# A change to a kernel

A Trainium2 kernel in raw Bass. Each change is traced through the code before it is run; then its result is given, and at the end why.

## The inputs

From the reference program:

~~~python
kernel_name = 'mk_cond_resid_d4_seqx_r8_a8b869'
~~~

The reference program's inputs, by name, type and shape:

~~~text
x: float32 [8, 128, 512]
itok_Bx16_0_63: int32 [8, 16]
itok_B_207_1644: int32 [8]
condB_coeff: float32 [8]
itok_B_2_6: int32 [8]
itok_B_3_7: int32 [8]
mask_Bx4096x4096_ik1: int32 [8, 512, 512]
L0_cond_Wq: float32 [4096, 512]
L0_cond_Wk: float32 [1024, 512]
L0_cond_Wv: float32 [1024, 512]
L0_cond_Wo: float32 [512, 4096]
L0_cond_q_norm_w: float32 [128]
L0_cond_k_norm_w: float32 [128]
L0_cond_k_cache: float32 [64, 32, 8, 128]
L0_cond_v_cache: float32 [64, 32, 8, 128]
L1_cond_W: float32 [512, 512]
L1_cond_b: float32 [512]
L2_cond_W_gate: float32 [1376, 512]
L2_cond_W_up: float32 [1376, 512]
L2_cond_W_down: float32 [512, 1376]
L2_cond_A_gate: float32 [1, 16, 16, 512]
L2_cond_B_gate: float32 [1, 16, 1376, 16]
L2_cond_A_up: float32 [1, 16, 16, 512]
L2_cond_B_up: float32 [1, 16, 1376, 16]
L2_cond_A_down: float32 [1, 16, 16, 1376]
L2_cond_B_down: float32 [1, 16, 512, 16]
L3_cond_weight: float32 [8, 512, 512]
~~~

## The kernel

This version passes the check below. Parts that the changes do not touch are left out, as marked.

~~~python
from contextlib import ExitStack
import numpy as np
import concourse.bass as bass
from concourse import mybir
F32 = mybir.dt.float32
F32R = mybir.dt.float32r
BF16 = mybir.dt.bfloat16
I32 = mybir.dt.int32
U32 = mybir.dt.uint32
ALU = mybir.AluOpType
ACT = mybir.ActivationFunctionType
P = 128
B, S, DM = 8, 128, 512
DC = DM // P
D = 128
HK, G = 8, 4
# ... lines 17 to 19 left out
KEYS = L + S
# ... lines 21 to 25 left out
F = 1376
FC = -(-F // P)
FR = F - (FC - 1) * P
NFREE = 512
FN = [(n, min(NFREE, F - n)) for n in range(0, F, NFREE)]
RANK = 16
# ... lines 32 to 39 left out
def three_pass(pe, out, l_hi, l_lo, r_hi, r_lo, first, last):
    pe.matmul(out, l_hi, r_hi, start=first, stop=False)
    pe.matmul(out, l_hi, r_lo, start=False, stop=False)
    return pe.matmul(out, l_lo, r_hi, start=False, stop=last)
def wait_apart(eng, sem, count, passed):
    eng.wait_ge(sem, count)
    if not isinstance(count, int):
        eng.sem_inc(passed, 1)
def make_identity(nc, pool, ident, step):
    pool.memset(ident, 0.0).then_inc(step, 1)
# ... lines 50 to 56 stand in the diff
        def sem(name):
            return ctx.enter_context(nc.semaphore(name))
        ps = ctx.enter_context(nc.psum_tensor("at_ps", [P, 8 * NFREE], F32))
        def bank(n, cols=NFREE):
            return ps[:, n * NFREE:n * NFREE + cols]
        SCORE_PARTS = [(0, KEYS // 2), (KEYS // 2, KEYS)]
        def slot(h):
            at = 2 * (h % 2) * NFREE + NFREE - SCORE_PARTS[1][0]
# ... lines 65 to 71 stand in the diff
        wkv_raw = sb("wkv_raw", [P, 2, DM])
        wo_raw = sb("wo_raw", [P, DC, G * D])
        wqT_hi = sb("wqT_hi", [P, DC, G * D], F32R)
# ... lines 75 to 77 left out
        woT_hi = sb("woT_hi", [P, G, DM], F32R)
        woT_lo = sb("woT_lo", [P, G, DM], F32R)
# ... lines 80 to 83 left out
        mask = sb("mask", [P, B, KEYS], BF16)
# ... lines 85 to 129 left out
        x_loaded = sem("x_loaded")
        small_loaded = sem("small_loaded")
        ident_step = sem("ident_step")
# ... lines 133 to 139 left out
        xT_hi_done = sem("xT_hi_done")
        xT_done = sem("xT_done")
# ... lines 142 to 184 left out
        oT_hi_done = sem("oT_hi_done")
        oT_done = sem("oT_done")
        y_in_psum = sem("y_in_psum")
# ... lines 188 to 194 stand in the diff
            return g * (B * per) + (b * per + k)
        def following(g, b):
            return (g, b + 1) if b + 1 < B else (g + 1, 0)
# ... lines 198 to 205 left out
        def _(sp):
            sp.dma_start(xres[:], x.rearrange("b s d -> s b d")).then_inc(x_loaded, 16)
            sp.dma_start(seq_i[:], seqlens.rearrange("(o b) -> o b", o=1).broadcast_to([P, B])).then_inc(small_loaded, 16)
            sp.dma_start(table_sb, block_table.rearrange("(o b) n -> o (b n)", o=1).broadcast_to([P, B * NPP])).then_inc(small_loaded, 16)
            sp.dma_start(qw_sb, qw.rearrange("(o d) -> o d", o=1).broadcast_to([P, D])).then_inc(small_loaded, 16)
            sp.dma_start(kw_sb, kw.rearrange("(o d) -> o d", o=1).broadcast_to([P, D])).then_inc(small_loaded, 16)
            sp.dma_start(invf_sb, inv_freq.rearrange("(o d) -> o d", o=1).broadcast_to([P, HALF])).then_inc(small_loaded, 16)
            def load_qkv(g):
                sp.dma_start(wq_raw[:], wq[bass.ds(g * (G * D), G * D), :].rearrange("(e p) d -> p e d", p=P)).then_inc(wqkv_loaded, 16)
                sp.dma_start(wkv_raw[:, 0, :], wk[bass.ds(g * D, D), :]).then_inc(wqkv_loaded, 16)
                sp.dma_start(wkv_raw[:, 1, :], wv[bass.ds(g * D, D), :]).then_inc(wqkv_loaded, 16)
            def load_wo(g):
                sp.dma_start(wo_raw[:], wo[:, bass.ds(g * (G * D), G * D)].rearrange("(n p) e -> p n e", p=P)).then_inc(wo_loaded, 16)
            load_qkv(0)
            load_wo(0)
            with sp.Fori(0, HK - 1) as g:
                sp.wait_ge(wqkv_in_psum, g * QKV_GROUPS + QKV_GROUPS)
# ... lines 223 to 232 stand in the diff
            pool.wait_ge(ident_step, 2)
            pool.iota(tok_i[:], pattern=[[0, 1]], base=0, channel_multiplier=1).then_inc(iota_done, 1)
            pool.iota(key_no_i, pattern=[[1, L]], base=0, channel_multiplier=0).then_inc(iota_done, 1)
# ... lines 236 to 238 left out
            pool.memset(mask[:, :, L:KEYS], 0.0).then_inc(iota_done, 1)
# ... lines 240 to 248 left out
            def next_head(g):
                wait_apart(pool, idx_ready, upto(g, B - 1, 1, 1), pool_passed)
                pool.tensor_scalar(head_no[:], head_no[:], 1.0, None, ALU.add).then_inc(head_step, 1)
            def start_gather(g, b):
                wait_apart(pool, head_step, g + 1, pool_passed)
                indices(b).then_inc(idx_ready, 1)
                wait_apart(pool, idx_ready, upto(g, b, 1, 1), pool_passed)
            def rotate_k(g, b):
                pool.wait_ge(k_turned, upto(g, b, 1, 1))
                pool.tensor_tensor(k_rot[:, 0:HALF], u_k[:, 0:HALF], w_k[:, HALF:D], ALU.subtract)
                pool.tensor_tensor(k_rot[:, HALF:D], u_k[:, HALF:D], w_k[:, 0:HALF], ALU.add).then_inc(k_rot_done, 1)
# ... lines 260 to 322 left out
        def _(act):
# ... lines 324 to 329 left out
            def hi(out, src, ready, count, done):
                act.wait_ge(ready, count)
                act.activation(out, src, ACT.Copy).then_inc(done, 1)
# ... lines 333 to 456 left out
            def lo(out, src, hi_part, hi_done, count, done):
                dve.wait_ge(hi_done, count)
                dve.tensor_tensor(out, src, hi_part.bitcast(F32), ALU.subtract).then_inc(done, 1)
# ... lines 460 to 571 left out
        def _(pe):
# ... lines 573 to 747 left out
                    times_v(g, b, 4)
            group(0, True, False)
            with pe.Fori(1, HK - 1) as g:
# ... lines 751 to 890 stand in the diff
        def sem(name):
            return ctx.enter_context(nc.semaphore("sw_" + name))
        ps = ctx.enter_context(nc.psum_tensor("sw_ps", [P, 8, NFREE], F32))
        ident = sb("ident", [P, P])
        gT_hi = sb("gT_hi", [P, DC, F], F32R)
        gT_lo = sb("gT_lo", [P, DC, F], F32R)
        uT_hi = sb("uT_hi", [P, DC, F], F32R)
        uT_lo = sb("uT_lo", [P, DC, F], F32R)
        dT_hi = sb("dT_hi", [P, FC, DM], F32R)
        dT_lo = sb("dT_lo", [P, FC, DM], F32R)
# ... lines 901 to 914 stand in the diff
            block = prep.enter_context(nc.Block())
# ... lines 916 to 944 stand in the diff
                for t in range(len(tiles)):
                    hi, _, src = place(t)
                    act.wait_ge(tile_in_psum, t + 1)
                    act.activation(hi, src, ACT.Copy).then_inc(tile_hi_done, 1)
            @block.vector
            def _(dve):
                for t in range(len(tiles)):
                    hi, lo, src = place(t)
                    dve.wait_ge(tile_hi_done, t + 1)
                    dve.tensor_tensor(lo, src, hi.bitcast(F32), ALU.subtract).then_inc(tile_done, 1)
# ... lines 955 to 972 stand in the diff
        tgu = sb("tgu", [R2, S], F32R)
        bguT = sb("bguT", [R2, F], F32R)
        T_LO = [slice(r, r + RANK) for r in (0, R2 // 2)]
        B_LO = [slice(r, r + RANK) for r in (2 * RANK, R2 // 2 + 2 * RANK)]
        adT = sb("adT", [P, FC, 2, RANK], F32R)
        td_hi = sb("td_hi", [2 * RANK, S], F32R)
        td_lo = sb("td_lo", [2 * RANK, S], F32R)
        bdT_hi = sb("bdT_hi", [2 * RANK, DM], F32R)
        bdT_lo = sb("bdT_lo", [2 * RANK, DM], F32R)
        w_raw = [sb(f"w_raw{j}", [P, DC, P]) for j in range(2)]
        wT_hi = sb("wT_hi", [P, DC, DM], F32R)
        wT_lo = sb("wT_lo", [P, DC, DM], F32R)
# ... lines 985 to 987 left out
        pool_passed = sem("pool_passed")
        sp_passed = sem("sp_passed")
        x_loaded = sem("x_loaded")
        lora_loaded = sem("lora_loaded")
        res_loaded = sem("res_loaded")
        w_loaded = [sem(f"w_loaded{j}") for j in range(2)]
        in_psum = sem("in_psum")
        hi_done = sem("hi_done")
        out_done = sem("out_done")
# ... lines 997 to 1000 left out
        pe_passed = sem("pe_passed")
        added = sem("added")
# ... lines 1003 to 1009 stand in the diff
        TURN = ADAPTER + FIRST
        LAST = ADAPTER + [ACT0, ACT1, ACT2, TD]
        TAIL = ADAPTER
        BANKS = [4, 5, 7]
        DOWN_BANK = 6
        def before(i, turn):
            if turn is AHEAD:
                return 0
            if turn is FIRST:
                return len(AHEAD)
            if turn is TAIL:
                return before(B - 1, LAST) + len(LAST)
            return (i - 1) * len(TURN) + (len(AHEAD) + len(FIRST))
        def number(i, step, turn):
            return before(i, turn) + turn.index(step)
        def step_bank(step, turn):
            first = 0 if turn is not AHEAD else 1
            return BANKS[(first + turn.index(step)) % 3]
        def leaving(step, turn):
            bk = ps[:, step_bank(step, turn), :]
            flat = lambda t: t.rearrange("p c s -> p (c s)")
            def whole(src, hi, lo, scale=1.0):
                return src, hi, scale, [(src, hi, lo)]
            if step in (ACT0, ACT1, ACT2):
                n = [ACT0, ACT1, ACT2].index(step)
                cs = slice(4 * n, min(4 * n + 4, FC))
# ... lines 1036 to 1045 left out
            if step in (BGU0, BGU1, BGU2):
                n, k = FN[[BGU0, BGU1, BGU2].index(step)]
                at = slice(n, n + k)
# ... lines 1049 to 1058 left out
        def _(sp):
            def load_next(i):
                sp.dma_start(x_next[:], x[bass.ds(i, 1)].rearrange("o s d -> (o s) d")).then_inc(x_loaded, 16)
                r = sp.value_load(lora_idx.rearrange("(o b) -> o b", o=1)[:, bass.ds(i, 1)], min_val=0, max_val=15)
                for m, (a, b_) in enumerate(((a_gate, b_gate), (a_up, b_up))):
                    for n in range(REPS - 1):
                        at = (m * REPS + n) * RANK
# ... lines 1066 to 1104 left out
        def _(pool):
# ... lines 1106 to 1108 left out
            pool.memset(act_t[:, F:FPAD], 0.0).then_inc(zeroed, 1)
            def repeat_ranks(loaded):
                wait_apart(pool, lora_loaded, loaded * 192 + 192, pool_passed)
                for m in range(2):
                    pool.tensor_copy(bgu_rep[:, :, m, :, :], bgu_raw[:, :, m, :].unsqueeze(2).broadcast_to([P, FC, REPS, RANK])).then_inc(repeated, 1)
                pool.tensor_copy(bd_rep[:], bd_raw[:].unsqueeze(2).broadcast_to([P, DC, 2, RANK])).then_inc(repeated, 1)
# ... lines 1115 to 1117 left out
            with pool.Fori(1, B - 1) as i:
                wait_apart(pool, in_psum, before(i, TURN), pool_passed)
                repeat_ranks(i + 1)
        @block.scalar
        def _(act):
            def hi(i, steps, turn):
                for step in steps:
                    if step in turn:
                        src, out_hi, scale, _ = leaving(step, turn)
                        act.wait_ge(in_psum, number(i, step, turn) + 1)
                        act.activation(out_hi, src, ACT.Copy, scale=scale).then_inc(hi_done, 1)
            def silu_of(i, n):
                at, k = FN[n]
                act.wait_ge(gu_in_psum, i * len(FN) + n + 1)
                act.activation(act_t[:, at:at + k], ps[:, 2 * (n % 2), 0:k], ACT.Silu).then_inc(silu_done, 1)
            def batch(i, turn):
                silu_of(i, 0)
                hi(i, (W0, W1, Z), turn)
# ... lines 1136 to 1142 stand in the diff
                batch(i, TURN)
            batch(B - 1, LAST)
            hi(B, TAIL, TAIL)
        @block.vector
        def _(dve):
            def lo(i, steps, turn):
                for step in steps:
                    if step in turn:
                        _, _, scale, parts = leaving(step, turn)
                        dve.wait_ge(hi_done, number(i, step, turn) + 1)
                        for src, h, out_lo in parts:
                            ins = dve.scalar_tensor_tensor(out=out_lo, in0=src, scalar=scale, in1=h.bitcast(F32), op0=ALU.mult, op1=ALU.subtract)
                        ins.then_inc(out_done, 1)
            def times_up(i, n):
                at, k = FN[n]
                dve.wait_ge(silu_done, i * len(FN) + n + 1)
                dve.tensor_tensor(act_t[:, at:at + k], ps[:, 2 * (n % 2) + 1, 0:k], act_t[:, at:at + k], ALU.mult).then_inc(act_done, 1)
            def finish(i):
                dve.wait_ge(product_done, i + 1)
                dve.tensor_tensor(x_res[:], ps[:, DOWN_BANK, :], x_res[:], ALU.add).then_inc(result_done, 1)
            def batch(i, turn):
                times_up(i, 0)
                lo(i, (W0, W1, Z), turn)
                times_up(i, 1)
                lo(i, (W2, W3, ACT0), turn)
                times_up(i, 2)
# ... lines 1169 to 1175 stand in the diff
                lo(i, (BD,), turn)
            dve.wait_ge(zeroed, 4)
            lo(0, AHEAD, AHEAD)
            batch(0, FIRST)
            with dve.Fori(1, B - 1) as i:
                batch(i, TURN)
            batch(B - 1, LAST)
# ... lines 1183 to 1185 left out
        def _(pe):
            def parts_done(i, step, turn):
                pe.wait_ge(out_done, number(i, step, turn) + 1)
            def free_bank(i, step, turn):
                k = turn.index(step)
                if turn is not AHEAD or k >= 3:
                    wait_apart(pe, out_done, number(i, step, turn) - (2 if k >= 2 else 1), pe_passed)
            def act_transposed(i, step, turn):
                n = [ACT0, ACT1, ACT2].index(step)
                pe.wait_ge(act_done, i * len(FN) + n + 1)
# ... lines 1196 to 1200 left out
            def next_transposed(i, step, turn, loaded):
                if step == X:
                    pe.wait_ge(x_loaded, loaded * 16 + 16)
                if step == AGU:
                    pe.wait_ge(lora_loaded, loaded * 192 + 192)
                if step in (BGU0, BD):
                    pe.wait_ge(repeated, loaded * 3 + 3)
                free_bank(i, step, turn)
                bk = ps[:, step_bank(step, turn), :]
                if step == X:
                    for c in range(DC):
                        ins = pe.transpose(bk[:, c * S:(c + 1) * S], x_next[:, c * P:(c + 1) * P], ident[:])
                elif step == AGU:
                    for c in range(DC):
                        ins = pe.transpose(bk[:, c * R2:(c + 1) * R2], agu_raw[:, c * P:(c + 1) * P], ident[0:R2, 0:R2])
                elif step in (BGU0, BGU1, BGU2):
                    n, k = FN[[BGU0, BGU1, BGU2].index(step)]
                    for at in range(n, n + k, P):
                        rows = min(P, F - at)
                        src = bgu_rep[0:rows, at // P].rearrange("p m t r -> p (m t r)")
                        ins = pe.transpose(bk[:, at - n:at - n + rows], src, ident[0:rows, 0:rows])
                elif step == AD:
                    for c in range(FC):
                        ins = pe.transpose(bk[:, c * RANK:(c + 1) * RANK], ad_raw[:, c * P:(c + 1) * P], ident[0:RANK, 0:RANK])
                else:
                    for c in range(DC):
                        src = bd_rep[:, c].rearrange("p t r -> p (t r)")
                        ins = pe.transpose(bk[0:2 * RANK, c * P:(c + 1) * P], src, ident[:])
                ins.then_inc(in_psum, 1)
            def adapter_transposed(i, step, turn):
# ... lines 1231 to 1237 left out
                for n in range(DC):
                    src = x_res[:, n * P:(n + 1) * P] if step == Z else w_raw[c % 2][:, n, :]
                    ins = pe.transpose(bk[:, n * P:(n + 1) * P], src, ident[:])
                ins.then_inc(in_psum, 1)
            def adapter_product(i, turn):
# ... lines 1243 to 1246 left out
                ins.then_inc(product_done, 1)
            def into_ranks(i, turn):
                parts_done(i, AGU, turn)
                free_bank(i, TGU, turn)
                for c in range(DC):
                    ins = three_pass(pe, ps[:, step_bank(TGU, turn), 0:S], aguT_hi[:, c, :], aguT_lo[:, c, :],
                                     xT_hi[:, c, :], xT_lo[:, c, :], c == 0, c == DC - 1)
                ins.then_inc(in_psum, 1)
            def gate_up(i, n):
                at, k = FN[n]
                cols = slice(at, at + k)
                if n == 2:
                    pe.wait_ge(act_done, i * len(FN) + 1)
                for m, (wh, wl) in enumerate(((gT_hi, gT_lo), (uT_hi, uT_lo))):
                    bk = ps[:, 2 * (n % 2) + m, 0:k]
                    for c in range(DC):
                        three_pass(pe, bk, xT_hi[:, c, :], xT_lo[:, c, :], wh[:, c, cols], wl[:, c, cols], c == 0, False)
# ... lines 1264 to 1269 stand in the diff
                    for step in (W0, W1, Z):
                        adapter_transposed(i, step, turn)
                gate_up(i, 1)
                if turn is not FIRST:
                    for step in (W2, W3):
                        adapter_transposed(i, step, turn)
                act_transposed(i, ACT0, turn)
                gate_up(i, 2)
# ... lines 1278 to 1291 stand in the diff
                    rows = P if c < FC - 1 else FR
                    ranks = adT[0:rows, c, :, :].rearrange("p t r -> p (t r)")
                    at = ps[0:2 * RANK, step_bank(TD, turn), 0:S]
# ... lines 1295 to 1312 stand in the diff
                else:
                    next_transposed(0, step, AHEAD, 0)
# ... lines 1315 to 1327 stand in the diff
        "L2_cond_A_gate", "L2_cond_B_gate", "L2_cond_A_up", "L2_cond_B_up", "L2_cond_A_down", "L2_cond_B_down",
        "L3_cond_weight"]
def kernel(**inputs):
# ... lines 1331 to 1334 left out
    for name in _INS:
        a = np.ascontiguousarray(inputs[name])
        arrays[f"in_{name}"] = a
        t[name] = nc.dram_tensor(f"in_{name}", a.shape, mybir.dt.from_np(a.dtype), kind="ExternalInput").ap()
# ... lines 1339 to 1351 stand in the diff
~~~

## The check

Each version is built for the chip and then run in the instruction-level simulator with its race detector on. The run must end, and the outputs must be finite and agree with the reference within bounds. A version can fail by a data race, a semaphore race, a deadlock, NaN or inf, wrong values, a read of memory that it has not written, or a refusal by the build. The simulator fills memory that was never written with NaN and refuses most reads of bytes that still belong to an earlier tile.

## Change 1, to the kernel above

~~~diff
--- before.py
+++ after.py
@@ -50,7 +50,7 @@
     pool.wait_ge(step, 1)
     pool.affine_select(out=ident, in_=ident, compare_op=ALU.not_equal, fill=1.0, base=0,
                        pattern=[[-1, P]], channel_multiplier=1).then_inc(step, 1)
-def attention(nc, x, block_table, seqlens, wq, wk, wv, wo, qw, kw, k_cache, v_cache, inv_freq, x_out):
+def attention(nc, x, block_table, seqlens, wq, wk, wv, wo, qw, kw, k_cache, v_cache, inv_freq, xres):
     with ExitStack() as ctx:
         def sb(name, shape, dt=F32):
             return ctx.enter_context(nc.sbuf_tensor("at_" + name, shape, dt))
@@ -65,7 +65,6 @@
             return ps[:, at:at + KEYS]
         Q_BANK, KV_BANK, A_BANK, B_BANK, O_BANK = 4, 5, 6, 7, 3
         ident = sb("ident", [P, P])
-        xres = sb("xres", [P, B, DM])
         xT_hi = sb("xT_hi", [P, DC, B * S], F32R)
         xT_lo = sb("xT_lo", [P, DC, B * S], F32R)
         wq_raw = sb("wq_raw", [P, G, DM])
@@ -188,7 +187,6 @@
         y_bank_free = sem("y_bank_free")
         pool_passed = sem("pool_passed")
         dve_passed = sem("dve_passed")
-        stored = sem("stored")
         QKV_GROUPS, WO_GROUPS = DC + DC // 2, G
         WEIGHT_BANKS = [A_BANK, B_BANK]
         def upto(g, b, per, k=0):
@@ -223,10 +221,6 @@
                 sp.wait_ge(wo_in_psum, g * WO_GROUPS + WO_GROUPS)
                 load_qkv(g + 1)
                 load_wo(g + 1)
-            for b in range(B):
-                sp.wait_ge(y_bank_free, 1 + upto(HK - 1, b, 1, 1))
-                sp.dma_start(x_out[b], xres[:, b, :]).then_inc(stored, 16)
-            sp.wait_ge(stored, 16 * B)
         @block.gpsimd
         def _(pool):
             make_identity(nc, pool, ident[:], ident_step)
@@ -751,140 +745,209 @@
                 group(g, False, False)
             group(HK - 1, False, True)
             output(HK, 0, range(G))
-def dense_signed(nc, x, w, bias, coeff, mask, x_out):
+def dense_signed(nc, xres, w, bias, coeff, mask, x_out):
     with ExitStack() as ctx:
         def sb(name, shape, dt=F32):
             return ctx.enter_context(nc.sbuf_tensor("ds_" + name, shape, dt))
         def sem(name):
-            return ctx.enter_context(nc.semaphore(name))
+            return ctx.enter_context(nc.semaphore("ds_" + name))
         ps = ctx.enter_context(nc.psum_tensor("ds_ps", [P, 8, NFREE], F32))
-        X_BANK, OUT_BANK, W_BANK = 0, 2, 4
+        X_BANK, DENSE_BANK, SIGN_BANK, W_BANK = 0, 2, 4, 4
         ident = sb("ident", [P, P])
         w_raw = sb("w_raw", [P, DC, DM])
-        wT = sb("wT", [P, DC, DM])
+        wT_hi = sb("wT_hi", [P, DC, DM], F32R)
+        wT_lo = sb("wT_lo", [P, DC, DM], F32R)
         bias_sb = sb("bias_sb", [P, DM])
         coeff_sb = sb("coeff_sb", [P, B])
-        coeff2 = sb("coeff2", [P, B])
-        neg_coeff = sb("neg_coeff", [P, B])
-        x_raw = [sb(f"x_raw{j}", [P, DM]) for j in range(2)]
-        x_bias = [sb(f"x_bias{j}", [P, DM]) for j in range(2)]
+        zero = sb("zero", [P, DM])
+        x_copy = sb("x_copy", [P, B, DM])
+        x_sum = sb("x_sum", [P, B])
+        sign_bias = sb("sign_bias", [P, B])
         mask_raw = [sb(f"mask_raw{j}", [P, DC, DM], I32) for j in range(2)]
         xT_hi = [sb(f"xT_hi{j}", [P, DC, S], F32R) for j in range(2)]
         xT_lo = [sb(f"xT_lo{j}", [P, DC, S], F32R) for j in range(2)]
-        both = [sb(f"both{j}", [P, DC, DM]) for j in range(2)]
+        x_in = [sb(f"x_in{j}", [P, DM]) for j in range(2)]
+        x_bias = [sb(f"x_bias{j}", [P, DM]) for j in range(2)]
+        signed = [sb(f"signed{j}", [P, DM]) for j in range(2)]
         m_hi = [sb(f"m_hi{j}", [P, DC, DM], F32R) for j in range(2)]
         m_lo = [sb(f"m_lo{j}", [P, DC, DM], F32R) for j in range(2)]
-        result = sb("result", [P, B, DM])
-        ident_step = sem("ds_ident_step")
-        w_loaded = sem("ds_w_loaded")
-        small_loaded = sem("ds_small_loaded")
-        x_loaded = [sem(f"ds_x_loaded{j}") for j in range(2)]
-        mask_loaded = [sem(f"ds_mask_loaded{j}") for j in range(2)]
-        w_in_psum = sem("ds_w_in_psum")
-        wT_done = sem("ds_wT_done")
-        coeff_ready = sem("ds_coeff_ready")
-        x_in_psum = sem("ds_x_in_psum")
-        xT_hi_done = sem("ds_xT_hi_done")
-        xT_done = sem("ds_xT_done")
-        x_bias_done = sem("ds_x_bias_done")
-        both_done = sem("ds_both_done")
-        m_hi_done = sem("ds_m_hi_done")
-        m_done = sem("ds_m_done")
-        product_done = sem("ds_product_done")
-        added = sem("ds_added")
-        stored = sem("ds_stored")
+        ident_step = sem("ident_step")
+        w_loaded = sem("w_loaded")
+        small_loaded = sem("small_loaded")
+        mask_loaded = [sem(f"mask_loaded{j}") for j in range(2)]
+        w_in_psum = sem("w_in_psum")
+        wT_hi_done = sem("wT_hi_done")
+        wT_done = sem("wT_done")
+        sums_done = sem("sums_done")
+        sign_bias_done = sem("sign_bias_done")
+        x_copied = sem("x_copied")
+        x_in_psum = sem("x_in_psum")
+        xT_hi_done = sem("xT_hi_done")
+        xT_done = sem("xT_done")
+        x_bias_done = sem("x_bias_done")
+        m_hi_done = sem("m_hi_done")
+        m_done = sem("m_done")
+        pool_passed = sem("pool_passed")
+        dense_done = sem("dense_done")
+        sign_done = sem("sign_done")
+        signed_done = sem("signed_done")
+        dense_added = sem("dense_added")
+        added = sem("added")
+        stored = sem("stored")
         PAIRS = B // 2
         block = ctx.enter_context(nc.Block())
         @block.sync
         def _(sp):
+            def load_mask(i, j):
+                sp.dma_start(mask_raw[j][:], mask[bass.ds(i, 1)].rearrange("o (c p) n -> p (o c) n", p=P)).then_inc(mask_loaded[j], 16)
             sp.dma_start(w_raw[:], w.rearrange("(c p) i -> p c i", p=P)).then_inc(w_loaded, 16)
             sp.dma_start(bias_sb[:], bias.rearrange("(o d) -> o d", o=1).broadcast_to([P, DM])).then_inc(small_loaded, 16)
             sp.dma_start(coeff_sb[:], coeff.rearrange("(o b) -> o b", o=1).broadcast_to([P, B])).then_inc(small_loaded, 16)
-            def load_x(i, j):
-                sp.dma_start(x_raw[j][:], x[bass.ds(i, 1)].rearrange("o s d -> (o s) d")).then_inc(x_loaded[j], 16)
-            def load_mask(i, j):
-                sp.dma_start(mask_raw[j][:], mask[bass.ds(i, 1)].rearrange("o (c p) n -> p (o c) n", p=P)).then_inc(mask_loaded[j], 16)
             for j in range(2):
-                load_x(j, j)
                 load_mask(j, j)
             with sp.Fori(0, PAIRS - 1) as p:
                 for j in range(2):
-                    sp.wait_ge(both_done, p * 2 + j + 1)
+                    sp.wait_ge(m_done, p * 2 + j + 1)
                     load_mask(p * 2 + j + 2, j)
-                    sp.wait_ge(added, p * 2 + j + 1)
-                    load_x(p * 2 + j + 2, j)
             for i in range(B):
                 sp.wait_ge(added, i + 1)
-                sp.dma_start(x_out[i], result[:, i, :]).then_inc(stored, 16)
+                sp.dma_start(x_out[i], xres[:, i, :]).then_inc(stored, 16)
             sp.wait_ge(stored, 16 * B)
         @block.gpsimd
         def _(pool):
             make_identity(nc, pool, ident[:], ident_step)
+            pool.memset(zero[:], 0.0).then_inc(ident_step, 1)
+            pool.wait_ge(ident_step, 3)
             pool.wait_ge(small_loaded, 32)
-            pool.tensor_scalar(coeff2[:], coeff_sb[:], 2.0, None, ALU.mult).then_inc(coeff_ready, 1)
-            pool.tensor_scalar(neg_coeff[:], coeff_sb[:], -1.0, None, ALU.mult).then_inc(coeff_ready, 1)
-            with pool.Fori(0, PAIRS) as p:
+            def copy_in(p, j):
+                if not isinstance(p, int):
+                    wait_apart(pool, x_in_psum, p * 2 + j - 1, pool_passed)
+                pool.tensor_tensor(x_in[j][:], xres[:, bass.ds(p * 2 + j, 1), :].rearrange("p o d -> p (o d)"), zero[:], ALU.add).then_inc(x_copied, 1)
+            def add_bias(p, j):
+                if not isinstance(p, int):
+                    wait_apart(pool, added, p * 2 + j - 1, pool_passed)
+                pool.tensor_tensor(x_bias[j][:], xres[:, bass.ds(p * 2 + j, 1), :].rearrange("p o d -> p (o d)"), bias_sb[:], ALU.add).then_inc(x_bias_done, 1)
+            def add_up(p, j):
+                pool.wait_ge(signed_done, p * 2 + j + 1)
+                wait_apart(pool, dense_added, p * 2 + j + 1, pool_passed)
+                pool.tensor_tensor(xres[:, bass.ds(p * 2 + j, 1), :].rearrange("p o d -> p (o d)"), x_bias[j][:], signed[j][:], ALU.add).then_inc(added, 1)
+            for j in range(2):
+                copy_in(0, j)
+                add_bias(0, j)
+            pool.wait_ge(sums_done, B)
+            with pool.Fori(1, PAIRS) as p:
                 for j in range(2):
-                    pool.wait_ge(x_loaded[j], p * 16 + 16)
-                    pool.tensor_tensor(x_bias[j][:], x_raw[j][:], bias_sb[:], ALU.add).then_inc(x_bias_done, 1)
+                    copy_in(p, j)
+                    add_up(p - 1, j)
+                    add_bias(p, j)
+            for j in range(2):
+                add_up(PAIRS - 1, j)
         @block.scalar
         def _(act):
+            for i in range(B):
+                act.activation(x_copy[:, i, :], xres[:, i, :], ACT.Copy, accum_out=x_sum[:, i:i + 1]).then_inc(sums_done, 1)
+            def x_and_mask(p, j):
+                act.wait_ge(x_in_psum, p * 2 + j + 1)
+                act.activation(xT_hi[j][:].rearrange("p c s -> p (c s)"), ps[:, X_BANK + j, :], ACT.Copy).then_inc(xT_hi_done, 1)
+            def mask_hi(p, j, first=True):
+                act.wait_ge(mask_loaded[j], p * 16 + 16)
+                if not first:
+                    act.wait_ge(sign_done, p * 2 + j - 1)
+                act.activation(m_hi[j][:], mask_raw[j][:], ACT.Copy, scale=2.0).then_inc(m_hi_done, 1)
+            def times_coeff(p, j):
+                at = bass.ds(p * 2 + j, 1)
+                act.wait_ge(sign_done, p * 2 + j + 1)
+                if not isinstance(p, int) or p > 0:
+                    act.wait_ge(added, p * 2 + j - 1)
+                act.activation(signed[j][:], ps[:, SIGN_BANK + j, :], ACT.Identity, scale=coeff_sb[:, at], bias=sign_bias[:, at]).then_inc(signed_done, 1)
             for c in range(DC):
                 act.wait_ge(w_in_psum, c + 1)
-                act.activation(wT[:, c, :], ps[:, W_BANK + c, :], ACT.Copy).then_inc(wT_done, 1)
-            with act.Fori(0, PAIRS) as p:
+                act.activation(wT_hi[:, c, :], ps[:, W_BANK + c, :], ACT.Copy).then_inc(wT_hi_done, 1)
+            for j in range(2):
+                x_and_mask(0, j)
+            for j in range(2):
+                mask_hi(0, j)
+            act.wait_ge(sign_bias_done, 1)
+            def turn(p):
                 for j in range(2):
-                    act.wait_ge(x_in_psum, p * 2 + j + 1)
-                    act.activation(xT_hi[j][:].rearrange("p c s -> p (c s)"), ps[:, X_BANK + j, :], ACT.Copy).then_inc(xT_hi_done, 1)
-                    act.wait_ge(both_done, p * 2 + j + 1)
-                    act.activation(m_hi[j][:], both[j][:], ACT.Identity, bias=neg_coeff[:, bass.ds(p * 2 + j, 1)]).then_inc(m_hi_done, 1)
+                    x_and_mask(p + 1, j)
+                    mask_hi(p + 1, j, first=False)
+                    times_coeff(p, j)
+            turn(0)
+            with act.Fori(1, PAIRS - 1) as p:
+                turn(p)
+            for j in range(2):
+                times_coeff(PAIRS - 1, j)
         @block.vector
         def _(dve):
-            dve.wait_ge(coeff_ready, 2)
-            dve.wait_ge(wT_done, DC)
-            with dve.Fori(0, PAIRS) as p:
+            flat = lambda t: t.rearrange("p c n -> p (c n)")
+            for c in range(DC):
+                dve.wait_ge(wT_hi_done, c + 1)
+                dve.tensor_tensor(wT_lo[:, c, :], ps[:, W_BANK + c, :], wT_hi[:, c, :].bitcast(F32), ALU.subtract).then_inc(wT_done, 1)
+            dve.wait_ge(small_loaded, 32)
+            dve.wait_ge(sums_done, B)
+            dve.scalar_tensor_tensor(out=sign_bias[:], in0=x_sum[:], scalar=-1.0, in1=coeff_sb[:], op0=ALU.mult, op1=ALU.mult).then_inc(sign_bias_done, 1)
+            def x_lo(p, j):
+                dve.wait_ge(xT_hi_done, p * 2 + j + 1)
+                dve.tensor_tensor(flat(xT_lo[j][:]), ps[:, X_BANK + j, :], flat(xT_hi[j][:]).bitcast(F32), ALU.subtract).then_inc(xT_done, 1)
+            def mask_lo(p, j):
+                dve.wait_ge(m_hi_done, p * 2 + j + 1)
+                dve.scalar_tensor_tensor(out=flat(m_lo[j][:]), in0=flat(mask_raw[j][:]), scalar=2.0, in1=flat(m_hi[j][:]).bitcast(F32),
+                                         op0=ALU.mult, op1=ALU.subtract).then_inc(m_done, 1)
+            def add_dense(p, j):
+                dve.wait_ge(dense_done, p * 2 + j + 1)
+                dve.wait_ge(x_bias_done, p * 2 + j + 1)
+                dve.tensor_tensor(x_bias[j][:], ps[:, DENSE_BANK + j, :], x_bias[j][:], ALU.add).then_inc(dense_added, 1)
+            for j in range(2):
+                x_lo(0, j)
+            for j in range(2):
+                mask_lo(0, j)
+            with dve.Fori(0, PAIRS - 1) as p:
                 for j in range(2):
-                    at = bass.ds(p * 2 + j, 1)
-                    dve.wait_ge(mask_loaded[j], p * 16 + 16)
-                    dve.scalar_tensor_tensor(out=both[j][:].rearrange("p c n -> p (c n)"), in0=mask_raw[j][:].rearrange("p c n -> p (c n)"),
-                                             scalar=coeff2[:, at], in1=wT[:].rearrange("p c n -> p (c n)"),
-                                             op0=ALU.mult, op1=ALU.add).then_inc(both_done, 1)
-                for j in range(2):
-                    at = bass.ds(p * 2 + j, 1)
-                    dve.wait_ge(xT_hi_done, p * 2 + j + 1)
-                    dve.tensor_tensor(xT_lo[j][:].rearrange("p c s -> p (c s)"), ps[:, X_BANK + j, :],
-                                      xT_hi[j][:].rearrange("p c s -> p (c s)").bitcast(F32), ALU.subtract).then_inc(xT_done, 1)
-                    dve.wait_ge(m_hi_done, p * 2 + j + 1)
-                    dve.scalar_tensor_tensor(out=m_lo[j][:].rearrange("p c n -> p (c n)"), in0=both[j][:].rearrange("p c n -> p (c n)"),
-                                             scalar=neg_coeff[:, at], in1=m_hi[j][:].rearrange("p c n -> p (c n)").bitcast(F32),
-                                             op0=ALU.add, op1=ALU.subtract).then_inc(m_done, 1)
-                for j in range(2):
-                    dve.wait_ge(product_done, p * 2 + j + 1)
-                    dve.wait_ge(x_bias_done, p * 2 + j + 1)
-                    dve.tensor_tensor(result[:, bass.ds(p * 2 + j, 1), :].rearrange("p o d -> p (o d)"), ps[:, OUT_BANK + j, :],
-                                      x_bias[j][:], ALU.add).then_inc(added, 1)
+                    add_dense(p, j)
+                    x_lo(p + 1, j)
+                    mask_lo(p + 1, j)
+            for j in range(2):
+                add_dense(PAIRS - 1, j)
         @block.tensor
         def _(pe):
+            def tokens(p, j):
+                pe.wait_ge(x_copied, p * 2 + j + 1)
+                for c in range(DC):
+                    ins = pe.transpose(ps[:, X_BANK + j, c * S:(c + 1) * S], x_in[j][:, c * P:(c + 1) * P], ident[:])
+                ins.then_inc(x_in_psum, 1)
+            def product(bank, j, hi, lo):
+                for c in range(DC):
+                    ins = three_pass(pe, ps[:, bank + j, :], xT_hi[j][:, c, :], xT_lo[j][:, c, :], hi[:, c, :], lo[:, c, :], c == 0, c == DC - 1)
+                return ins
+            def batch(p, j):
+                pe.wait_ge(xT_done, p * 2 + j + 1)
+                if not isinstance(p, int) or p > 0:
+                    pe.wait_ge(dense_added, p * 2 + j - 1)
+                    pe.wait_ge(signed_done, p * 2 + j - 1)
+                product(DENSE_BANK, j, wT_hi, wT_lo).then_inc(dense_done, 1)
+                pe.wait_ge(m_done, p * 2 + j + 1)
+                product(SIGN_BANK, j, m_hi[j], m_lo[j]).then_inc(sign_done, 1)
             pe.wait_ge(ident_step, 2)
+            for j in range(2):
+                tokens(0, j)
             pe.wait_ge(w_loaded, 16)
             for c in range(DC):
                 for o in range(DC):
                     ins = pe.transpose(ps[:, W_BANK + c, o * P:(o + 1) * P], w_raw[:, o, c * P:(c + 1) * P], ident[:])
                 ins.then_inc(w_in_psum, 1)
-            with pe.Fori(0, PAIRS) as p:
+            pe.wait_ge(wT_done, DC)
+            batch(0, 0)
+            tokens(1, 0)
+            batch(0, 1)
+            tokens(1, 1)
+            with pe.Fori(1, PAIRS - 1) as p:
                 for j in range(2):
-                    pe.wait_ge(x_loaded[j], p * 16 + 16)
-                    for c in range(DC):
-                        ins = pe.transpose(ps[:, X_BANK + j, c * S:(c + 1) * S], x_raw[j][:, c * P:(c + 1) * P], ident[:])
-                    ins.then_inc(x_in_psum, 1)
-                for j in range(2):
-                    pe.wait_ge(xT_done, p * 2 + j + 1)
-                    pe.wait_ge(m_done, p * 2 + j + 1)
-                    for c in range(DC):
-                        ins = three_pass(pe, ps[:, OUT_BANK + j, :], xT_hi[j][:, c, :], xT_lo[j][:, c, :],
-                                         m_hi[j][:, c, :], m_lo[j][:, c, :], c == 0, c == DC - 1)
-                    ins.then_inc(product_done, 1)
-def swiglu_adapters(nc, x, w_gate, w_up, w_down, a_gate, b_gate, a_up, b_up, a_down, b_down, lora_idx, weight, ids, out):
+                    batch(p, j)
+                    tokens(p + 1, j)
+            for j in range(2):
+                batch((PAIRS - 1), j)
+def swiglu_adapters(nc, x, w_gate, w_up, w_down, a_gate, b_gate, a_up, b_up, a_down, b_down, lora_idx, weight, ids, out, free):
     with ExitStack() as ctx:
         def sb(name, shape, dt=F32):
             return ctx.enter_context(nc.sbuf_tensor("sw_" + name, shape, dt))
@@ -901,14 +964,17 @@
         ident_step = sem("ident_step")
         with ExitStack() as prep:
             raws = [prep.enter_context(nc.sbuf_tensor(f"sw_raw{m}", [P, FC, DM], F32)) for m in range(2)]
-            down_raw = raws[0][:].rearrange("p c d -> p (c d)")[:, 0:DC * F].rearrange("p (c f) -> p c f", c=DC)
-            raw_loaded = [sem(f"raw_loaded{m}") for m in range(3)]
+            raw_loaded = [sem(f"raw_loaded{n}") for n in range(3 * len(FN))]
             tile_in_psum = sem("tile_in_psum")
             tile_hi_done = sem("tile_hi_done")
             tile_done = sem("tile_done")
-            tiles = [(m, c, n, k) for m in range(2) for c in range(DC) for n, k in FN] + [(2, c, 0, DM) for c in range(FC)]
+            tiles = [(m, c, n, k, m * len(FN) + g) for m in range(2) for g, (n, k) in enumerate(FN) for c in range(DC)]
+            tiles += [(2, c, 0, DM, 2 * len(FN) + c // 4) for c in range(FC)]
+            def down_piece(g):
+                n, k = FN[g]
+                return raws[0][:].rearrange("p c d -> p (c d)")[:, DC * n:DC * (n + k)].rearrange("p (c f) -> p c f", c=DC)
             def place(t):
-                m, c, n, k = tiles[t]
+                m, c, n, k, _ = tiles[t]
                 rows = P if m < 2 or c < FC - 1 else FR
                 hi, lo = ((gT_hi, gT_lo), (uT_hi, uT_lo), (dT_hi, dT_lo))[m]
                 return hi[0:rows, c, n:n + k], lo[0:rows, c, n:n + k], ps[0:rows, t % 8, 0:k]
@@ -916,29 +982,33 @@
             @block.sync
             def _(sp):
                 for m, w in enumerate((w_gate, w_up)):
-                    sp.dma_start(raws[m][:, 0:FC - 1, :], w[0:(FC - 1) * P].rearrange("(c p) d -> p c d", p=P)).then_inc(raw_loaded[m], 16)
-                    sp.dma_start(raws[m][0:FR, FC - 1, :], w[(FC - 1) * P:F]).then_inc(raw_loaded[m], 16)
+                    for g, (n, k) in enumerate(FN):
+                        done, full = raw_loaded[m * len(FN) + g], k // P
+                        sp.dma_start(raws[m][:, n // P:n // P + full, :], w[n:n + full * P].rearrange("(c p) d -> p c d", p=P)).then_inc(done, 16)
+                        if k % P:
+                            sp.dma_start(raws[m][0:k % P, n // P + full, :], w[n + full * P:n + k]).then_inc(done, 16)
                 sp.wait_ge(tile_in_psum, DC * len(FN))
-                sp.dma_start(down_raw, w_down.rearrange("(c p) f -> p c f", p=P)).then_inc(raw_loaded[2], 16)
+                for g, (n, k) in enumerate(FN):
+                    sp.dma_start(down_piece(g), w_down.rearrange("(c p) f -> p c f", p=P)[:, :, n:n + k]).then_inc(raw_loaded[2 * len(FN) + g], 16)
             @block.gpsimd
             def _(pool):
                 make_identity(nc, pool, ident[:], ident_step)
             @block.tensor
             def _(pe):
                 pe.wait_ge(ident_step, 2)
-                for t, (m, c, n, k) in enumerate(tiles):
-                    if t % (DC * len(FN)) == 0:
-                        pe.wait_ge(raw_loaded[m], 32 if m < 2 else 16) if t <= 2 * DC * len(FN) else None
+                for t, (m, c, n, k, piece) in enumerate(tiles):
+                    if c % DC == 0:
+                        pe.wait_ge(raw_loaded[piece], 32 if m < 2 and k % P else 16)
                     if t >= 8:
                         pe.wait_ge(tile_done, t - 7)
+                    rows = P if m < 2 or c < FC - 1 else FR
                     for at in range(n, n + k, P):
                         cols = min(P, n + k - at)
                         if m < 2:
                             src = raws[m][0:cols, at // P, c * P:(c + 1) * P]
-                            ins = pe.transpose(ps[:, t % 8, at - n:at - n + cols], src, ident[0:cols, 0:cols])
                         else:
-                            rows = P if c < FC - 1 else FR
-                            ins = pe.transpose(ps[0:rows, t % 8, at:at + P], down_raw[:, at // P, c * P:c * P + rows], ident[:])
+                            src = down_piece(c // 4)[:, at // P, (c % 4) * P:(c % 4) * P + rows]
+                        ins = pe.transpose(ps[0:rows, t % 8, at - n:at - n + cols], src, ident[0:cols, 0:cols])
                     ins.then_inc(tile_in_psum, 1)
             @block.scalar
             def _(act):
@@ -955,18 +1025,25 @@
         FPAD = FC * P
         REPS = 4
         R2 = 2 * REPS * RANK
-        x_next = sb("x_next", [P, DM])
-        x_res = sb("x_res", [P, DM])
+        carved = [0]
+        def carve(shape):
+            size = int(np.prod(shape))
+            flat = free[:].rearrange("p c d -> p (c d)")[:, carved[0]:carved[0] + size]
+            carved[0] += size
+            names = "abcd"[:len(shape)]
+            return flat.rearrange(f"p ({' '.join(names)}) -> p {' '.join(names)}", **dict(zip(names, shape)))
+        x_next = carve([DM])
+        x_res = carve([DM])
         xT_hi = sb("xT_hi", [P, DC, S], F32R)
         xT_lo = sb("xT_lo", [P, DC, S], F32R)
-        act_t = sb("act_t", [P, FPAD])
+        act_t = carve([FPAD])
         actT_hi = sb("actT_hi", [P, FC, S], F32R)
         actT_lo = sb("actT_lo", [P, FC, S], F32R)
         agu_raw = sb("agu_raw", [R2, DM])
         bgu_raw = sb("bgu_raw", [P, FC, 2, RANK])
         ad_raw = sb("ad_raw", [RANK, FPAD])
         bd_raw = sb("bd_raw", [P, DC, RANK])
-        bgu_rep = sb("bgu_rep", [P, FC, 2, REPS, RANK])
+        bgu_rep = carve([FC, 2, REPS, RANK])
         bd_rep = sb("bd_rep", [P, DC, 2, RANK])
         aguT_hi = sb("aguT_hi", [P, DC, R2], F32R)
         aguT_lo = sb("aguT_lo", [P, DC, R2], F32R)
@@ -1003,7 +1080,7 @@
         product_done = sem("product_done")
         result_done = sem("result_done")
         stored = sem("stored")
-        W0, W1, Z, W2, W3, ACT0, ACT1, X, AGU, BGU0, ACT2, BGU1, BGU2, TGU, TD, AD, BD = range(17)
+        W0, W1, Z, W2, W3, ACT0, ACT1, X, ACT2, AGU, BGU0, BGU1, TD, BGU2, TGU, AD, BD = range(17)
         ADAPTER = [W0, W1, Z, W2, W3]
         AHEAD = [X, AGU, BGU0, BGU1, BGU2, TGU, AD, BD]
         FIRST = list(range(ACT0, BD + 1))
@@ -1136,7 +1213,7 @@
                 silu_of(i, 1)
                 hi(i, (W2, W3, ACT0), turn)
                 silu_of(i, 2)
-                hi(i, (ACT1, X, AGU, BGU0, ACT2, BGU1, BGU2, TGU, TD, AD, BD), turn)
+                hi(i, (ACT1, X, ACT2, AGU, BGU0, BGU1, TD, BGU2, TGU, AD, BD), turn)
             hi(0, AHEAD, AHEAD)
             batch(0, FIRST)
             with act.Fori(1, B - 1) as i:
@@ -1169,7 +1246,7 @@
                 lo(i, (ACT1,), turn)
                 if turn is not FIRST:
                     finish(i - 1)
-                lo(i, (X, AGU, BGU0, ACT2, BGU1, BGU2, TGU, TD, AD), turn)
+                lo(i, (X, ACT2, AGU, BGU0, BGU1, TD, BGU2, TGU, AD), turn)
                 dve.wait_ge(down_in_psum, i + 1)
                 dve.wait_ge(res_loaded, i * 16 + 16)
                 dve.tensor_tensor(x_res[:], ps[:, DOWN_BANK, :], x_res[:], ALU.add).then_inc(added, 1)
@@ -1264,6 +1341,15 @@
                     r = slice(m * (R2 // 2), (m + 1) * (R2 // 2))
                     ins = pe.matmul(bk, tgu[r, :], bguT[r, cols], start=False, stop=True)
                 ins.then_inc(gu_in_psum, 1)
+            def down(cs):
+                for c in cs:
+                    rows = P if c < FC - 1 else FR
+                    three_pass(pe, ps[:, DOWN_BANK, :], actT_hi[0:rows, c, :], actT_lo[0:rows, c, :],
+                               dT_hi[0:rows, c, :], dT_lo[0:rows, c, :], c == 0, False)
+            def follow(i, steps, turn):
+                if turn is not LAST:
+                    for step in steps:
+                        next_transposed(i, step, turn, i + 1)
             def batch(i, turn):
                 gate_up(i, 0)
                 if turn is not FIRST:
@@ -1278,14 +1364,16 @@
                 act_transposed(i, ACT1, turn)
                 if turn is not FIRST:
                     adapter_product(i, turn)
-                if turn is not LAST:
-                    for step in (X, AGU, BGU0):
-                        next_transposed(i, step, turn, i + 1)
+                follow(i, (X,), turn)
                 act_transposed(i, ACT2, turn)
-                if turn is not LAST:
-                    for step in (BGU1, BGU2):
-                        next_transposed(i, step, turn, i + 1)
-                    into_ranks(i, turn)
+                follow(i, (AGU,), turn)
+                if turn is not FIRST:
+                    pe.wait_ge(result_done, i)
+                down(range(0, 4))
+                follow(i, (BGU0,), turn)
+                parts_done(i, ACT1, turn)
+                down(range(4, 8))
+                follow(i, (BGU1,), turn)
                 parts_done(i, ACT2, turn)
                 free_bank(i, TD, turn)
                 for c in range(FC):
@@ -1295,18 +1383,14 @@
                     pe.matmul(at, ranks, actT_hi[0:rows, c, :], start=c == 0, stop=False)
                     ins = pe.matmul(at, ranks, actT_lo[0:rows, c, :], start=False, stop=c == FC - 1)
                 ins.then_inc(in_psum, 1)
-                if turn is not FIRST:
-                    pe.wait_ge(result_done, i)
-                for c in range(FC):
-                    rows = P if c < FC - 1 else FR
-                    three_pass(pe, ps[:, DOWN_BANK, :], actT_hi[0:rows, c, :], actT_lo[0:rows, c, :],
-                               dT_hi[0:rows, c, :], dT_lo[0:rows, c, :], c == 0, False)
+                follow(i, (BGU2,), turn)
+                down(range(8, FC))
                 if turn is not LAST:
-                    next_transposed(i, AD, turn, i + 1)
+                    into_ranks(i, turn)
+                follow(i, (AD,), turn)
                 parts_done(i, TD, turn)
                 three_pass(pe, ps[:, DOWN_BANK, :], td_hi[:], td_lo[:], bdT_hi[:], bdT_lo[:], False, True).then_inc(down_in_psum, 1)
-                if turn is not LAST:
-                    next_transposed(i, BD, turn, i + 1)
+                follow(i, (BD,), turn)
             for step in AHEAD:
                 if step == TGU:
                     into_ranks(0, AHEAD)
@@ -1315,13 +1399,22 @@
             pe.wait_ge(out_done, len(AHEAD))
             batch(0, FIRST)
             with pe.Fori(1, B - 1) as i:
-                pe.wait_ge(out_done, before(i, TURN))
+                pe.wait_ge(out_done, before(i, TURN) - 2)
                 batch(i, TURN)
-            pe.wait_ge(out_done, before(B - 1, LAST))
+            pe.wait_ge(out_done, before(B - 1, LAST) - 2)
             batch(B - 1, LAST)
             for step in TAIL:
                 adapter_transposed(B, step, TAIL)
             adapter_product(B, TAIL)
+def stages(nc, t, inv_freq, x_mid, out):
+    with ExitStack() as ctx:
+        xres = ctx.enter_context(nc.sbuf_tensor("xres", [P, B, DM], F32))
+        attention(nc, t["x"], t["itok_Bx16_0_63"], t["itok_B_207_1644"], t["L0_cond_Wq"], t["L0_cond_Wk"], t["L0_cond_Wv"],
+                  t["L0_cond_Wo"], t["L0_cond_q_norm_w"], t["L0_cond_k_norm_w"], t["L0_cond_k_cache"], t["L0_cond_v_cache"],
+                  inv_freq, xres)
+        dense_signed(nc, xres, t["L1_cond_W"], t["L1_cond_b"], t["condB_coeff"], t["mask_Bx4096x4096_ik1"], x_mid)
+        swiglu_adapters(nc, x_mid, *[t[f"L2_cond_{n}"] for n in ("W_gate", "W_up", "W_down", "A_gate", "B_gate", "A_up", "B_up", "A_down", "B_down")],
+                        t["itok_B_2_6"], t["L3_cond_weight"], t["itok_B_3_7"], out, xres)
 _INS = ["x", "itok_Bx16_0_63", "itok_B_207_1644", "condB_coeff", "itok_B_2_6", "itok_B_3_7", "mask_Bx4096x4096_ik1",
         "L0_cond_Wq", "L0_cond_Wk", "L0_cond_Wv", "L0_cond_Wo", "L0_cond_q_norm_w", "L0_cond_k_norm_w",
         "L0_cond_k_cache", "L0_cond_v_cache", "L1_cond_W", "L1_cond_b", "L2_cond_W_gate", "L2_cond_W_up", "L2_cond_W_down",
@@ -1339,13 +1432,8 @@
     inv = (1.0 / np.power(np.float32(THETA), np.arange(0, D, 2, dtype=np.float32) / np.float32(D))).astype(np.float32)
     arrays["inv_freq"] = inv
     inv_freq = nc.dram_tensor("inv_freq", inv.shape, F32, kind="ExternalInput").ap()
-    stage = [nc.dram_tensor(f"x_stage{n}", (B, S, DM), F32).ap() for n in range(2)]
+    x_mid = nc.dram_tensor("x_mid", (B, S, DM), F32).ap()
     out = nc.dram_tensor("out", (B, S, DM), F32, kind="ExternalOutput").ap()
-    attention(nc, t["x"], t["itok_Bx16_0_63"], t["itok_B_207_1644"], t["L0_cond_Wq"], t["L0_cond_Wk"], t["L0_cond_Wv"],
-              t["L0_cond_Wo"], t["L0_cond_q_norm_w"], t["L0_cond_k_norm_w"], t["L0_cond_k_cache"], t["L0_cond_v_cache"],
-              inv_freq, stage[0])
-    dense_signed(nc, stage[0], t["L1_cond_W"], t["L1_cond_b"], t["condB_coeff"], t["mask_Bx4096x4096_ik1"], stage[1])
-    swiglu_adapters(nc, stage[1], *[t[f"L2_cond_{n}"] for n in ("W_gate", "W_up", "W_down", "A_gate", "B_gate", "A_up", "B_up", "A_down", "B_down")],
-                    t["itok_B_2_6"], t["L3_cond_weight"], t["itok_B_3_7"], out)
+    stages(nc, t, inv_freq, x_mid, out)
     r = run_bass_kernel_spmd(nc, [arrays], core_ids=[0])
     return r.results[0]["out"]
~~~

### Trace

1. Hunks in order.
   - `attention` loses its stores and its own `xres`; the buffer comes from `stages`.
   - `dense_signed` is rewritten: banks X 0-1, DENSE 2-3, SIGN 4-5, W 4-7; new `wT_hi/lo`, `x_in`, `signed`, `x_sum`, `sign_bias`; new semaphores.
   - The SwiGLU prep loads in nine pieces with a new tile order.
   - `carve` puts `x_next`, `x_res`, `act_t`, `bgu_rep` into `xres`.
   - Steps are renumbered; `down` is split; turn-start waits drop by 2.
   - `stages` replaces the direct calls.

2. Is `xres` complete when `dense_signed` reads it? The removed block took the `y_bank_free` and `stored` waits with it. What remains is the end of the attention block. The prep block relies on the same boundary: its last eight `tile_done` increments have no waiter, yet the next block reads `dT_lo`. ACT and Pool therefore read finished rows. Writes to `xres` start only after Pool's `sums_done >= B`, so the row sums see old data.

3. Algebra. Before: x(Wᵀ + c(2m-1)) + x + b. After: DENSE gives xWᵀ; `signed` = c·(x·2m) + `sign_bias`, with `sign_bias` = -`x_sum`·c. Tokens are on partitions, so the [P,1] scale and bias columns are right. The Trainium skill's ScalarE page allows pointer scale and bias and an accumulator output. Values agree.

4. Dense PE, first trips.
   - `tokens(0,0)`, `tokens(0,1)` need `x_copied` 1 and 2; Pool copies without waiting on PE. `zero` is covered by `ident_step` 3.
   - W transposes fill banks 4-7; `wT_done >= 4` precedes SIGN in bank 4.
   - `batch(0,0)` needs `xT_done` 1 and `m_done` 1. `tokens(1,0)` overwrites bank 0 after `xT_done` 1, hence after both readers, and needs `x_copied` 3 from `copy_in(1,0)`, which waits `x_in_psum >= 1`.

   Can ACT overwrite `xT_hi[0]` under the SIGN product? It waits `x_in_psum` 3, from transposes behind that product; the TensorE page says matmuls complete in program order. `m_hi[0]` waits `sign_done` 1.

5. Cycle test. `tokens(1,1)` needs `x_copied` 4, behind `add_up(0,0)`, which needs `signed_done` 1 and `dense_added` 1. ACT reaches `times_coeff(0,0)` after `x_in_psum` 3, mask 2 (SP loads after `m_done` 1) and `sign_done` 1, all met. DVE reaches `add_dense(0,0)` after `dense_done` 1 and `x_bias_done` 1.

   Middle p=1: `batch(1,0)` waits `dense_added` 1, `signed_done` 1; `tokens(2,0)` needs `x_copied` 5, after `add_up(0,1)`, needing counts 2. `times_coeff(1,0)` waits `added` 1. Last: PE `batch(3,j)`, DVE `add_dense(3,j)`, ACT `times_coeff(3,j)`, Pool `add_up(3,j)`; `added` reaches 8 and SP stores eight rows. No cycle.

6. Slots of two. `copy_in(p,j)` waits `x_in_psum` 2p+j-1, exactly the previous use; `add_bias` waits `added` 2p+j-1, the last `x_bias[j]` reader. DENSE and SIGN banks wait on their readers' 2p+j-1. Each `mask_raw[j]` reload follows `m_done`, which follows `m_hi`. All line up.

7. Prep. 24 gate/up tiles plus 11 down make 35. Gate/up pieces 2 and 5 have k=352: two full chunks plus 96 rows, two DMAs, wait 32; other pieces 16. The last partial chunk reads only 96 rows. Down pieces start at 4n, ending at 5504 <= 5632 floats, and load after 12 gate tiles. For c=10, columns 256 to 352 of a 352-wide piece. Bounds are exact.

8. Space. Carved floats: 512+512+1408+1408 = 3840 of 4096. Main-phase growth is 16384-15360 = 1024 bytes. Visible bytes: weights 4·22016+2·22528+512 = 133632, `xres` 16384; the remaining printed buffers (4096+11264+2048+1408+5632+256+512+4096+512+5504+1408+1024+4096+4096+16384) give 62336. Total 212352 against about 212,800 (≈208 KiB on the SBUF page), about 450 bytes spare. Lines 985 to 987 are left out, so buffers there cannot be counted. Prep: 133632+45056+16384 = 195072, which fits.

9. Step order. PE issues W0,W1,Z,W2,W3,ACT0,ACT1,X,ACT2,AGU,BGU0,BGU1,TD,BGU2,TGU,AD,BD. ACT's list matches; DVE's matches, with the addition before BD. AD is out before the last down matmul, so DVE reaches `down_in_psum` without a cycle. `LAST` = nine steps in the same order.

10. Does `before(...) - 2` let `gate_up(i,0)` read stale data? The two unfinished steps are AD and BD; X, the BGUs and TGU are done. W0 then waits number-1 (AD done), W1 waits for BD. Banks: W0 uses 4, where after a 17-step turn index 15 (AD) sat; covered. W1 uses 5, index 16; covered. W2 and later use number-2, or the same bank three steps back. This closes, including after the 12-step FIRST.

11. `down(range(0, 4))` has no `parts_done` for ACT0. In TURN, AGU's `free_bank` waits through index 6, ACT1. In FIRST AGU is index 4, so indices 0 and 1 are done. In LAST no AGU exists, and ACT2's wait covers only indices 0 to 4. Is ACT0 unfinished there? `pe.wait_ge(result_done, i)` remains: DVE raises it in `finish(i - 1)`, queued after `lo` of ACT0 and ACT1. VectorE is strict FIFO, and `lo` already signals several parts through its last instruction. Ordered.

12. Overwrites. X, AGU and BGU follow `gate_up(i,2)`; AD follows TD's matmuls; BD follows the final `three_pass`. Transposes interleaved with `down` use banks 4, 5, 7, so by the PSUM page's zero region they leave bank 6's bits alone. Bank 6 restarts after `result_done`. `bgu_rep` is rewritten after `before(i, TURN)` transposes. SP's reload waits (1066 to 1104) are unprinted.

13. `xres` reuse in SwiGLU: SP waits `stored` 16·8 before the dense block ends, and the carved bytes are written by SwiGLU's own loads, memset, `tensor_copy` and Silu before being read. `x_mid` is also complete.

14. Weighing: no printed line yields a fault. The riskiest access is LAST's early `down`, closed by `result_done`; the thin space margin and unprinted reload waits are the residue. The forecast is that the version should pass.

Verdict before the run: it passes the check (chance of passing: 82 in 100).

### Result

The version passed the check.

## Why change 1 passed

A near version failed with a data race:

~~~text
PsumBankConflict: PSUM bank conflict (core 0): PE WRITE(ds_ps) and the earlier Activation READ(ds_ps) both use PSUM bank 5, partitions 0-31, and nothing orders them: the earlier instruction is Activation instruction #1404 and engine PE is only synchronized with Activation instructions through #1403.
Prior Instruction I-7716 : ACT Activation out=[dt.float32@ds_signed1_set:[[512, 128], [1, 512]]] in=[dt.float32@ds_ps_set+2560:[[4096, 128], [1, 512]], dt.float32@ds_sign_bias_set:R[Activation_tmp_7712][[8, 128], [1, 1]], dt.float32@ds_coeff_sb_set:R[Activation_tmp_7714][[8, 128], [1, 1]], 0] func=ActivationFunctionType.Identity  update:S[ds_signed_done]++1
[cut]
~~~

From that version to this one:

~~~diff
--- before.py
+++ after.py
@@ -923,5 +923,5 @@
             def batch(p, j):
                 pe.wait_ge(xT_done, p * 2 + j + 1)
-                if not isinstance(p, int):
+                if not isinstance(p, int) or p > 0:
                     pe.wait_ge(dense_added, p * 2 + j - 1)
                     pe.wait_ge(signed_done, p * 2 + j - 1)
~~~

The place closest to breaking is the tail call `batch((PAIRS - 1), j)`, where `p` is a Python integer. With `PAIRS` = 4 and `j` = 1, the guard `if not isinstance(p, int) or p > 0:` admits 3, so PE waits `signed_done >= 6`, the increment of `times_coeff(2, 1)`, before `product(SIGN_BANK, 1, ...)` writes bank 5.

The near version tested only `not isinstance(p, int)`, so both tail batches skipped the two waits. Its message names the ACT read into `ds_signed1` at `ds_ps` element 2560, which is 5·512, with PE synchronized only through the instruction before. That fits the code: `m_done` 8 follows `mask_hi(3, 1)`, and ACT issues `times_coeff(2, 1)` directly after it. The trip is worked out from the code; the message gives the bank and buffer.

Bank 4 had another order: `tokens(3, 1)` needs `x_copied` 8, behind `add_up(2, 0)`, which waits `signed_done` 5. Bank 3 is covered by `xT_done` 8, since `add_dense(2, 1)` precedes `x_lo(3, 1)`.

The rule is the PSUM page's: different engines must not access one bank and quadrant at once. The message applies it.

The trace in hindsight. The forecast was right. Step 6 decided it: "DENSE and SIGN banks wait on their readers' 2p+j-1" is the wait that the near version loses. It states the formula without testing the guard for the integer 3, and step 5 only lists `batch(3,j)`, so the tail was not worked out. 

Steps 10 and 11 use bank waits of `adapter_transposed` and `act_transposed` that stand in left-out lines of their bodies, without saying so. Step 8 (buffers in lines 985 to 987) and step 12 (SP's reload waits) name their gaps. The pass settles for this build and simulator that the space suffices and that no race or deadlock was reported; a chip run is not run.

To carry over. When the last trips of a software loop are peeled into calls with a Python integer, evaluate each first-use guard for that integer, and check that the slot's or PSUM bank's wait on its previous reader is still emitted.
